# A change to a kernel

A Trainium2 kernel in Tile for eight cores. Each change is traced through the code before it is run; then its result is given, and at the end why.

## The inputs

From the reference program:

~~~python
kernel_name = 'mk_adaln_d2_jaxref_r8_6ee58f'
~~~

The reference program's inputs, by name, type and shape, before any split over the cores:

~~~text
L0_attn_x_bld: bfloat16 [32, 256, 128]
L0_attn_Wq: bfloat16 [128, 16, 64]
L0_attn_Wkv_down: bfloat16 [128, 32]
L0_attn_Wk_up: bfloat16 [32, 16, 64]
L0_attn_Wv_up: bfloat16 [32, 16, 64]
L0_attn_Wout: bfloat16 [16, 64, 128]
L0_ffn_sg_w: bfloat16 [256, 128]
L0_ffn_su_w: bfloat16 [256, 128]
L0_ffn_sd_w: bfloat16 [128, 256]
L0_ffn_router_w: bfloat16 [8, 128]
L0_ffn_routing_bias: bfloat16 [8]
L0_ffn_wg: bfloat16 [8, 256, 128]
L0_ffn_wu: bfloat16 [8, 256, 128]
L0_ffn_wd: bfloat16 [8, 128, 256]
L0_c: bfloat16 [32, 128]
L0_wmod: bfloat16 [128, 768]
L1_attn_W_z: bfloat16 [128, 128]
L1_attn_W_params: bfloat16 [96, 128]
L1_attn_conv_w: bfloat16 [128, 1, 4]
L1_attn_W_dt: bfloat16 [128, 64]
L1_attn_b_dt: bfloat16 [128]
L1_attn_A_log: bfloat16 [128, 16]
L1_attn_D: bfloat16 [128]
L1_attn_W_out: bfloat16 [128, 128]
L1_ffn_W_r: bfloat16 [128, 128]
L1_ffn_W_k: bfloat16 [128, 128]
L1_ffn_W_v: bfloat16 [128, 128]
L1_ffn_mu_r: bfloat16 [128]
L1_ffn_mu_k: bfloat16 [128]
L1_c: bfloat16 [32, 128]
L1_wmod: bfloat16 [128, 768]
~~~

## The kernel

This version passes the check below. Parts that the changes do not touch are left out, as marked.

~~~python
import contextlib
import math
import concourse.bass as bass
import concourse.tile as tile
from concourse import mybir
F32, F16, BF16 = mybir.dt.float32, mybir.dt.float16, mybir.dt.bfloat16
AF = mybir.ActivationFunctionType
ALU = mybir.AluOpType
AX = mybir.AxisListType
NB = 4
T = 256
NT = NB * T
ALL = [list(range(8))]
LIMIT = 75.0
def input_shard_spec():
    b = ("core_a", "core_b", "hbm")
    return {
        "L0_attn_x_bld": (b, None, None),
        "L0_c": (b, None),
        "L1_c": (b, None),
    }
def kernel(tc, ins, outs):
    nc = tc.nc
    ins = {k: v[:] for k, v in ins.items()}
    out = outs[0][:]
    V, S, G, PE, SP = nc.vector, nc.scalar, nc.gpsimd, nc.tensor, nc.sync
    with tc.tile_pool(name="const", bufs=1) as cp, \
         tc.tile_pool(name="work", bufs=2) as wp, \
         tc.tile_pool(name="ps1", bufs=2, space=bass.MemoryType.PSUM) as p1, \
         tc.tile_pool(name="ps2", bufs=2, space=bass.MemoryType.PSUM) as p2, \
         tc.tile_pool(name="psa", bufs=2, space=bass.MemoryType.PSUM) as pa, \
         tc.tile_pool(name="dram", bufs=1, space=bass.MemoryType.DRAM) as dp:
        p1state = {"n": 0, "only": None}
        def ps1(dt=F32):
            p1state["n"] += 1
            tag = p1state["only"] or "AB" + str(p1state["n"] % 2)
            return p1.tile([128, 512 if dt == F32 else 1024], dt, name="ps1", tag=tag, bufs=1)
        def psden():
            return p1.tile([128, 512], F32, name="psden", tag="AB1", bufs=1)
        def ps2(dt=F32):
            return p2.tile([128, 2, 512 if dt == F32 else 1024], dt, name="ps2", tag="ps2")
        def psa(dt=F32):
            return pa.tile([128, 512], dt, name="psa", tag="psa")
        def ct(shape, dt, name):
            return cp.tile(shape, dt, name=name)
        cT = ct([128, 8], BF16, "cT")
        xb = ct([128, 8, 128], BF16, "xb")
        xsrc = ins["L0_attn_x_bld"].rearrange("b (p t) d -> p b (t d)", t=2)
        xv = xb[:].rearrange("p (b t) d -> p b (t d)", t=2)
        with nc.allow_non_contiguous_dma(reason="tiny"):
            S.dma_start(out=cT[:, 0:4], in_=ins["L0_c"].rearrange("b d -> d b"))
            S.dma_start(out=cT[:, 4:8], in_=ins["L1_c"].rearrange("b d -> d b"))
        S.dma_start(out=xv[:, 0:2], in_=xsrc[:, 0:2])
        tc.keep_in_program_order(S.preload_act_table_set("natural_log_exp_and_others"))
        wkvd = ct([128, 32], BF16, "wkvd")
        wmod = [ct([128, 768], BF16, "wmod0"), ct([128, 768], BF16, "wmod1")]
        G.dma_start(out=wmod[0][:], in_=ins["L0_wmod"])
        G.dma_start(out=wmod[1][:], in_=ins["L1_wmod"])
        wout = ct([128, 8, 128], BF16, "wout")
        G.dma_start(out=wout[:], in_=ins["L0_attn_Wout"].rearrange("(g two) k o -> (two k) g o", two=2))
        def tr(name, src, shape):
            t = ct(shape, BF16, name)
            SP.dma_start_transpose(out=t[:], in_=src)
            return t
        wkT = tr("wkT", ins["L0_attn_Wk_up"].rearrange("c h k -> c (h k)"), [128, 8, 32])
        wqT = tr("wqT", ins["L0_attn_Wq"].rearrange("d h k -> d (h k)"), [128, 8, 128])
        SP.dma_start(out=wkvd[:], in_=ins["L0_attn_Wkv_down"])
        SP.dma_start(out=xv[:, 2:4], in_=xsrc[:, 2:4])
        wvT = tr("wvT", ins["L0_attn_Wv_up"].rearrange("c h k -> c (h k)"), [128, 8, 32])
        rwT = ct([128, 8], BF16, "rwT")
        rbias = ct([128, 8], BF16, "rbias")
        cw = ct([128, 4], BF16, "cw")
        wdt = ct([128, 64], BF16, "wdt")
        vecs = ct([128, 4], BF16, "vecs")
        alog = ct([128, 16], BF16, "alog")
        sgT = tr("sgT", ins["L0_ffn_sg_w"], [128, 256])
        suT = tr("suT", ins["L0_ffn_su_w"], [128, 256])
        sdT = tr("sdT", ins["L0_ffn_sd_w"], [128, 2, 128])
        with nc.allow_non_contiguous_dma(reason="tiny"):
            SP.dma_start(out=rwT[:], in_=ins["L0_ffn_router_w"].rearrange("e d -> d e"))
            SP.dma_start(out=rbias[:], in_=ins["L0_ffn_routing_bias"].partition_broadcast(128))
        wgT = tr("wgT", ins["L0_ffn_wg"].rearrange("e i h -> (e i) h"), [128, 2048])
        wuT = tr("wuT", ins["L0_ffn_wu"].rearrange("e i h -> (e i) h"), [128, 2048])
        wdT = tr("wdT", ins["L0_ffn_wd"].rearrange("e h i -> (e h) i"), [128, 2, 1024])
        with nc.allow_non_contiguous_dma(reason="tiny"):
            SP.dma_start(out=cw[:], in_=ins["L1_attn_conv_w"].rearrange("e o k -> e (o k)"))
            SP.dma_start(out=wdt[:], in_=ins["L1_attn_W_dt"])
            SP.dma_start(out=alog[:], in_=ins["L1_attn_A_log"])
            for i, k in enumerate(("L1_attn_b_dt", "L1_attn_D", "L1_ffn_mu_r", "L1_ffn_mu_k")):
                SP.dma_start(out=vecs[:, i:i + 1], in_=ins[k].rearrange("(d o) -> d o", o=1))
        wzT = tr("wzT", ins["L1_attn_W_z"], [128, 128])
        wpT = tr("wpT", ins["L1_attn_W_params"], [128, 96])
        woT = tr("woT", ins["L1_attn_W_out"], [128, 128])
        wrT = tr("wrT", ins["L1_ffn_W_r"], [128, 128])
        wkkT = tr("wkkT", ins["L1_ffn_W_k"], [128, 128])
        wvvT = tr("wvvT", ins["L1_ffn_W_v"], [128, 128])
        idf = ct([128, 128], F32, "idf")
        V.memset(idf[:], 0.0)
        G.affine_select(out=idf[:], in_=idf[:], compare_op=ALU.not_equal, fill=1.0, base=0,
                        pattern=[[-1, 128]], channel_multiplier=1)
        idh = ct([128, 128], F16, "idh")
        V.memset(idh[:], 0.0)
        G.affine_select(out=idh[:], in_=idh[:], compare_op=ALU.not_equal, fill=1.0, base=0,
                        pattern=[[-1, 128]], channel_multiplier=1)
# ... lines 105 to 117 left out
        G.affine_select(out=nlo16[:], in_=nlo16[:], compare_op=ALU.not_equal, fill=1.0, base=0,
                        pattern=[[-1, 4], [-32, 4]], channel_multiplier=1)
        V.reduce_sum(out=nlo[:], in_=nlo16[:].rearrange("p a b -> p (a b)"), axis=AX.X)
        V.tensor_scalar_add(out=nlo[:], in0=nlo[:], scalar1=-1.0)
        ebase = ct([128, 8], F32, "ebase")
        V.memset(ebase[:], math.e)
        mhalf = ct([128, 4], F32, "mhalf")
        V.memset(mhalf[:], -0.5)
        cf = ct([128, 8], F32, "cf")
        V.tensor_copy(out=cf[:], in_=cT[:])
        th = ct([128, 8], F32, "th")
        S.activation(out=th[:], in_=cf[:], func=AF.Exp, scale=-1.0)
        sc = ct([128, 8], F32, "sc")
        V.tensor_scalar_add(out=th[:], in0=th[:], scalar1=1.0)
        V.reciprocal(out=th[:], in_=th[:])
        V.tensor_tensor(out=sc[:], in0=cf[:], in1=th[:], op=ALU.mult)
# ... lines 134 to 139 left out
        mod = ct([128, 2, 6, 4], F32, "mod")
        pm = ps1()
        for l in range(2):
            for j in range(6):
# ... lines 144 to 146 left out
        V.reduce_sum(out=mod[:].rearrange("p l j b -> p (l j) b"), in_=pm[:, 0:144].rearrange("p (lj k b) -> p lj b k", k=3, b=4), axis=AX.X)
        modv = mod[:].rearrange("p l (h j) b -> p j (l h) b", j=3)
        V.tensor_scalar_add(out=modv[:, 1], in0=modv[:, 1], scalar1=1.0)
        gate = ct([128, 4, 4, 128], F32, "gate")
        def gates():
# ... lines 152 to 158 left out
            gscr = dp.tile([4, 4, 128], F32, name="gscr")
# ... lines 160 to 172 left out
        S.mul(out=wqk[:].rearrange("p (a g) m -> p a (g m)", a=2), in_=pq[:, :, 0:256], mul=0.125)
        wkv4 = ct([128, 4, 32], BF16, "wkv4")
        G.tensor_copy(out=wkv4[:], in_=wkvd[:].unsqueeze(1).broadcast_to([128, 4, 32]))
# ... lines 176 to 187 left out
        def ln(gr, src, dt=F16, act=False, ps=ps1):
            mv = wp.tile([128, 4, 2], F32, name="mv", tag="mv")
            for t in range(4):
                st = wp.tile([128, 6], F32, name="st", tag="st", bufs=4)
                V.bn_stats(out=st[:], in_=src[:, 4 * gr + t, :])
                V.bn_aggr(out=mv[:, t, :], in_=st[:])
            rs = wp.tile([128, 4], F32, name="rs", tag="rs")
            if act:
                S.activation(out=rs[:], in_=mv[:, :, 1], func=AF.Ln, bias=epst[:, 0:1])
                S.activation(out=rs[:], in_=rs[:], func=AF.Exp, scale=-0.5)
            else:
                G.tensor_scalar(out=rs[:], in0=mv[:, :, 1], scalar1=1e-5, scalar2=None, op0=ALU.add)
                G.tensor_tensor(out=rs[:], in0=rs[:], in1=mhalf[:], op=ALU.pow)
            xn = wp.tile([128, 4, 128], dt, name="xn", tag="xn" + str(dt), bufs=1 if dt == F32 else 2)
            for t in range(4):
                V.tensor_scalar(out=xn[:, t, :], in0=src[:, 4 * gr + t, :], scalar1=mv[:, t, 0:1],
                                scalar2=rs[:, t:t + 1], op0=ALU.subtract, op1=ALU.mult)
            def trans():
                pt = ps(dt)
                for t in range(4):
                    PE.transpose(out=pt[:, t * 128:(t + 1) * 128], in_=xn[:, t, :],
                                 identity=(idf if dt == F32 else idh)[:])
                return pt[:, 0:512]
            return trans
        def nat(ap):
            return ap.rearrange("d (p t) -> d t p", t=2)
        def tp(ap):
            return ap.rearrange("d (t p) -> d t p", t=2)
        def resid(gr, gi, ps, src):
            tmp = wp.tile([128, 2, 2, 128], F32, name="tmp", tag="tmp", bufs=1)
            xs = x[:, 4 * gr:4 * gr + 4, :].rearrange("p (b t) d -> p b t d", t=2)
            V.tensor_tensor(out=tmp[:], in0=ps.rearrange("p (b t d) -> p b t d", b=2, t=2),
                            in1=gate[:, gi, 2 * gr:2 * gr + 2].unsqueeze(2).broadcast_to([128, 2, 2, 128]), op=ALU.mult)
            V.tensor_tensor(out=x[:, 4 * gr:4 * gr + 4, :], in0=src[:, 4 * gr:4 * gr + 4, :],
                            in1=tmp[:].rearrange("p b t d -> p (b t) d"), op=ALU.add)
# ... lines 223 to 236 left out
        def qk(gr):
            tr_ = ln(gr, xb, act=True)
            yield
            pt = tr_()
            yield
            for b in (2 * gr, 2 * gr + 1):
                c0 = b * T
                if gr or b == 1:
                    V.tensor_scalar(out=nat(h1[:, c0:c0 + T]), in0=tp(pt[:, (b % 2) * T:(b % 2) * T + T]), scalar1=mod[:, 0, 1, b:b + 1],
                                    scalar2=mod[:, 0, 0, b:b + 1], op0=ALU.mult, op1=ALU.add)
                else:
                    S.activation(out=nat(h1[:, c0:c0 + T]), in_=tp(pt[:, (b % 2) * T:(b % 2) * T + T]), func=AF.Identity,
                                 scale=mod[:, 0, 1, b:b + 1], bias=mod[:, 0, 0, b:b + 1])
            yield
            c0 = gr * 512
            pl = ps1()
            PE.matmul(pl[:], lhsT=wkv4[:].rearrange("p a c -> p (a c)"), rhs=h1[:, c0:c0 + 512], start=True, stop=True)
            V.tensor_copy(out=latT[:, c0:c0 + 512], in_=pl[:])
            yield
            q_of(gr, 0)
            yield
            pl = ps1()
            for t in range(4):
                PE.matmul(pl[:, 32 * t:32 * t + 32], lhsT=h1[:, c0 + 128 * t:c0 + 128 * t + 128], rhs=wkvd[:],
                          start=True, stop=True)
            V.tensor_copy(out=lat[:, 4 * gr:4 * gr + 4, :].rearrange("p a c -> p (a c)"), in_=pl[:, 0:128])
            yield
            for g in range(1, 4):
                q_of(gr, g)
                yield
        marks = {}
        def attn_out(b):
            c0 = b * T
            po = ps1()
            for t in range(2):
                for g in range(4):
                    PE.matmul(po[:, t * 128:t * 128 + 128], lhsT=zT[:, g, c0 + t * 128:c0 + t * 128 + 128], rhs=w2[:, g, :],
                              start=(g == 0), stop=(g == 3))
            tmp = wp.tile([128, 2, 128], F32, name="tmpa", tag="tmp", bufs=1)
            V.tensor_tensor(out=tmp[:], in0=po[:, 0:256].rearrange("p (t d) -> p t d", t=2),
                            in1=gate[:, 0, b:b + 1].broadcast_to([128, 2, 128]), op=ALU.mult)
            V.tensor_tensor(out=x[:, 2 * b:2 * b + 2, :], in0=xb[:, 2 * b:2 * b + 2, :], in1=tmp[:], op=ALU.add)
            yield
        live, zds, zus, dens = {}, {}, {}, {}
        def attn_s(h):
            i, hh = h // 2, h % 2
            b, g = i // 4, i % 4
            c0 = b * T
            ps = ps2()
            for k in range(2):
                for j in range(2):
                    r = 32 * (hh * 2 + j)
                    if k == 0:
                        PE.matmul(ps[:, j, 0:256], lhsT=latT[r:r + 32, c0:c0 + 128], rhs=qT[r:r + 32, g, c0:c0 + T], start=True, stop=True)
                    else:
                        PE.matmul(ps[:, j, 256:384], lhsT=latT[r:r + 32, c0 + 128:c0 + 256], rhs=qT[r:r + 32, g, c0 + 128:c0 + T], start=True, stop=True)
            return ps
        def attn_e(h, ps):
            pp = wp.tile([128, 2, 512], BF16, name="pp", tag="pp", bufs=6)
            marks["e"] = S.activation(out=pp[:, :, 0:384], in_=ps[:, :, 0:384], func=AF.Exp)
            dg = pp[:].rearrange("p j (k q) -> p j k q", q=256)[:, :, :, 0:128]
            marks["sel"] = G.affine_select(out=dg, in_=dg, compare_op=ALU.is_ge, fill=0.0, base=0,
                                           pattern=[[0, 2], [0, 2], [1, 128]], channel_multiplier=-1)
            live.setdefault(h // 2, []).append(pp)
        def attn_pv(i, k):
            b, g = i // 4, i % 4
            if k == 0:
                if g == 0:
                    dens[b] = psden()
                ps, o = dens[b], 0
            else:
                if g % 2 == 0:
                    zds[b] = psa()
                    PE.matmul(zds[b][:], lhsT=xb[:, 0, :], rhs=xb[:, 0:4, :], start=True, stop=True)
                ps, o = zds[b], (g % 2) * 256
            for t in range(2):
                for r in range(4):
                    lh = lat[:, 2 * b + t, :] if k else oh[:, g, :]
                    src = live[i][r // 2][:, r % 2, 0:256] if t == 0 else live[i][r // 2][:, r % 2, 256:384]
                    if k:
                        PE.matmul(ps[32 * r:32 * r + 32, o + t * 128:o + 256], lhsT=lh, rhs=src, start=(t == 0), stop=(t == 1))
                    else:
                        PE.matmul(ps[32 * r:32 * r + 32, t * 128:256], lhsT=lh, rhs=src, start=(g == 0 and t == 0), stop=(g == 3 and t == 1),
                                  skip_group_check=True)
            if k and g % 2:
                zu = wp.tile([128, 2, 256], F32, name="zu", tag="a", bufs=4)
                marks["zu"] = V.tensor_copy(out=zu[:].rearrange("p a q -> p (a q)"), in_=ps[:])
                zus[b, g // 2] = zu
            if k:
                live.pop(i)
        def norm(b):
            c0 = b * T
            rd = wp.tile([128, 256], F32, name="rd", tag="rd", bufs=1)
            S.activation(out=rd[:], in_=dens[b][:, 0:256], func=AF.Ln)
            marks["rd"] = S.activation(out=rd[:], in_=rd[:], func=AF.Exp, scale=-1.0)
            rh = wp.tile([128, 2, 256], BF16, name="rh", tag="rh", bufs=1)
            V.tensor_copy(out=rh[:, 0], in_=rd[:])
            V.scalar_tensor_tensor(out=rh[:, 1], in0=rh[:, 0], scalar=nlo[:, 0:1], in1=rd[:], op0=ALU.mult, op1=ALU.add)
            yield
            yield
            yield
            for a in range(2):
                pr = ps1()
                for g in range(2):
                    PE.matmul(pr[:, g * 256:g * 256 + 256], lhsT=sel[:, 2 * a + g].rearrange("p r d -> p (r d)"), rhs=rh[:, 1], start=True, stop=True)
                v = lambda ap: ap.rearrange("p g (q t) -> p g t q", t=2)
                marks["z"] = V.tensor_tensor(out=zT[:, 2 * a:2 * a + 2, c0:c0 + T].rearrange("p g (t q) -> p g t q", t=2),
                                             in0=v(zus[b, a][:]), in1=v(pr[:].rearrange("p (g q) -> p g q", g=2)), op=ALU.mult)
                yield
        blk = ct([128, 4], F32, "blk")
        V.memset(blk[:], 1.0)
        G.affine_select(out=blk[:], in_=blk[:], compare_op=ALU.is_ge, fill=0.0, base=0, pattern=[[-32, 4]], channel_multiplier=1)
        G.affine_select(out=blk[:], in_=blk[:], compare_op=ALU.is_ge, fill=0.0, base=31, pattern=[[32, 4]], channel_multiplier=-1)
# ... lines 350 to 352 left out
        def bound(gr):
            c0 = gr * 512
            for g in range(4):
                V.tensor_reduce(out=aq[:, gr, g], in_=qT[:, g, c0:c0 + 512].rearrange("p (b t) -> p b t", b=2), op=ALU.max, axis=AX.X,
                                apply_absolute_value=True)
                yield
            sq = wp.tile([128, 4, 32], F32, name="sq", tag="sq", bufs=1)
            lt = lat[:, 4 * gr:4 * gr + 4, :]
            V.tensor_tensor(out=sq[:], in0=lt, in1=lt, op=ALU.mult)
            V.reduce_sum(out=l2m[:, 4 * gr:4 * gr + 4], in_=sq[:], axis=AX.X)
            yield
        def bound_flag():
            aqf = aq[:].rearrange("p a g b -> p (a g b)")
            V.tensor_tensor(out=aqf, in0=aqf, in1=aqf, op=ALU.mult)
            lm = ct([128, 1], F32, "lm")
            V.reduce_max(out=lm[:], in_=l2m[:], axis=AX.X)
            yield
            yield
            pb = ps1()
            PE.matmul(pb[0:4, 0:16], lhsT=blk[:], rhs=aqf, start=True, stop=True)
            qm = ct([4, 1], F32, "qm")
            V.reduce_max(out=qm[:], in_=pb[0:4, 0:16], axis=AX.X)
            yield
            yield
            pb = ps1()
            PE.matmul(pb[0:1, 0:128], lhsT=lm[:], rhs=idf[:], start=True, stop=True)
            PE.matmul(pb[0:1, 128:132], lhsT=qm[:], rhs=idf[0:4, 0:4], start=True, stop=True)
            b2 = ct([1, 2], F32, "b2")
            V.reduce_max(out=b2[:, 0:1], in_=pb[0:1, 0:128], axis=AX.X)
            V.reduce_max(out=b2[:, 1:2], in_=pb[0:1, 128:132], axis=AX.X)
            V.tensor_tensor(out=b2[:, 0:1], in0=b2[:, 0:1], in1=b2[:, 1:2], op=ALU.mult)
            V.tensor_scalar(out=flag[:], in0=b2[:, 0:1], scalar1=LIMIT * LIMIT, scalar2=None, op0=ALU.is_le)
        def slow_attn(b, g):
            fl = lambda ap: ap.rearrange("p a c -> p (a c)")
            qs = wp.tile([128, 256], F16, name="qs", tag="qs", bufs=1)
            ls = wp.tile([128, 256], F16, name="ls", tag="ls", bufs=1)
            la = wp.tile([128, 64], F16, name="la", tag="la", bufs=1)
            V.tensor_copy(out=qs[:], in_=fl(qT)[:, bass.ds(g * NT + b * T, T)])
            V.tensor_copy(out=ls[:], in_=latT[:, bass.ds(b * T, T)])
            V.tensor_copy(out=la[:], in_=fl(lat[:])[:, bass.ds(b * 64, 64)])
            z = psa()
            for t in range(2):
                n = 128 * (t + 1)
                sb = wp.tile([128, 4, 256], F32, name="sb", tag="sb", bufs=1)
                for a in range(2):
                    ps = ps2()
                    for j in range(2):
                        r = 32 * (2 * a + j)
                        PE.matmul(ps[:, j, 0:n], lhsT=qs[r:r + 32, 128 * t:128 * t + 128], rhs=ls[r:r + 32, 0:n], start=True, stop=True)
                    V.tensor_copy(out=sb[:, 2 * a:2 * a + 2, 0:n], in_=ps[:, :, 0:n])
                dg = sb[:, :, 128 * t:128 * t + 128]
                G.affine_select(out=dg, in_=dg, compare_op=ALU.is_ge, fill=-3e38, base=0, pattern=[[0, 4], [-1, 128]], channel_multiplier=1)
                mx = wp.tile([128, 4], F32, name="mx", tag="mx", bufs=1)
                V.reduce_max(out=mx[:], in_=sb[:, :, 0:n], axis=AX.X)
                V.tensor_tensor(out=sb[:, :, 0:n], in0=sb[:, :, 0:n], in1=mx[:].unsqueeze(2).broadcast_to([128, 4, n]), op=ALU.subtract)
                S.activation(out=sb[:, :, 0:n], in_=sb[:, :, 0:n], func=AF.Exp)
                V.reduce_sum(out=mx[:], in_=sb[:, :, 0:n], axis=AX.X)
                V.reciprocal(out=mx[:], in_=mx[:])
                p16 = wp.tile([128, 4, 256], F16, name="p16", tag="sl")
                V.tensor_tensor(out=p16[:, :, 0:n], in0=sb[:, :, 0:n], in1=mx[:].unsqueeze(2).broadcast_to([128, 4, n]), op=ALU.mult)
                for k in range(t + 1):
                    pt = ps1(F16)
                    for r in range(4):
                        PE.transpose(out=pt[:, r * 128:r * 128 + 128], in_=p16[:, r, k * 128:k * 128 + 128], identity=idh[:])
                    pT = wp.tile([128, 512], F16, name="pT", tag="xe", bufs=3)
                    V.tensor_copy(out=pT[:], in_=pt[:, 0:512])
                    for r in range(4):
                        PE.matmul(z[32 * r:32 * r + 32, 128 * t:128 * t + 128], lhsT=la[:, 32 * k:32 * k + 32], rhs=pT[:, r * 128:r * 128 + 128],
                                  start=(k == 0), stop=(k == t))
            V.tensor_copy(out=tp(qs[:]), in_=nat(z[:, 0:256]))
            V.tensor_copy(out=fl(zT)[:, bass.ds(g * NT + b * T, T)], in_=qs[:])
        h2 = ct([128, NT], F16, "h2")
        wscr = dp.tile([2, 8, 512], F16, name="wscr")
        cscr = dp.tile([2, 16, 512], F16, name="cscr")
        cB = ct([128, 2, 16, 512], F16, "cB")
        rw32 = ct([128, 8], F32, "rw32")
        rb32 = ct([128, 8], F32, "rb32")
        NE = 9
        def router(gr):
            c0 = gr * 512
            tr_ = ln(gr, x, F32, act=(gr == 0))
            yield
            yield
            pt = tr_()
            yield
            h32 = wp.tile([128, 512], F32, name="h32", tag="h32", bufs=1)
            for b in (2 * gr, 2 * gr + 1):
                o = (b % 2) * T
                V.tensor_scalar(out=h32[:, o:o + T], in0=pt[:, o:o + T], scalar1=mod[:, 0, 4, b:b + 1], scalar2=mod[:, 0, 3, b:b + 1],
                                op0=ALU.mult, op1=ALU.add)
            V.tensor_copy(out=h2[:, c0:c0 + 512], in_=h32[:])
            yield
            pl = ps1()
            for t in range(4):
                PE.matmul(pl[:, t * 8:t * 8 + 8], lhsT=h32[:, t * 128:(t + 1) * 128], rhs=rw32[:], start=True, stop=True)
            yield
            lg = wp.tile([128, 4, 8], F32, name="lg", tag="lg")
            V.tensor_tensor(out=lg[:], in0=pl[:, 0:32].rearrange("p (t e) -> p t e", t=4),
                            in1=rb32[:].unsqueeze(1).broadcast_to([128, 4, 8]), op=ALU.add)
            m12 = wp.tile([128, 2, 4], F32, name="m12", tag="m12")
            V.reduce_max(out=m12[:, 0], in_=lg[:], axis=AX.X)
            ge1 = wp.tile([128, 4, 8], F32, name="ge1", tag="ge1")
            l2 = wp.tile([128, 4, 8], F32, name="l2", tag="l2")
            fl = lambda a: a[:].rearrange("p a b -> p (a b)")
            bc = lambda v: v.unsqueeze(2).broadcast_to([128, 4, 8])
            V.tensor_tensor(out=ge1[:], in0=lg[:], in1=bc(m12[:, 0]), op=ALU.is_ge)
            V.scalar_tensor_tensor(out=fl(l2), in0=fl(ge1), scalar=-1e30, in1=fl(lg), op0=ALU.mult, op1=ALU.add)
            V.reduce_max(out=m12[:, 1], in_=l2[:], axis=AX.X)
            V.tensor_tensor(out=l2[:], in0=l2[:], in1=bc(m12[:, 1]), op=ALU.is_ge)
            m12f = m12[:].rearrange("p a b -> p (a b)")
            V.tensor_scalar_mul(out=m12f, in0=m12f, scalar1=-1.0)
            if gr == 0:
                S.activation(out=m12f, in_=m12f, func=AF.Exp)
            else:
                G.tensor_tensor(out=m12f, in0=ebase[:], in1=m12f, op=ALU.pow)
            V.tensor_scalar_add(out=m12f, in0=m12f, scalar1=1.0)
            V.reciprocal(out=m12f, in_=m12f)
            sm = wp.tile([128, 4], F32, name="sm", tag="sm")
            V.tensor_tensor(out=sm[:], in0=m12[:, 0], in1=m12[:, 1], op=ALU.add)
            V.reciprocal(out=sm[:], in_=sm[:])
            V.tensor_tensor(out=m12[:], in0=m12[:], in1=sm[:].unsqueeze(1).broadcast_to([128, 2, 4]), op=ALU.mult)
            V.tensor_tensor(out=ge1[:], in0=ge1[:], in1=bc(m12[:, 0]), op=ALU.mult)
            V.tensor_tensor(out=l2[:], in0=l2[:], in1=bc(m12[:, 1]), op=ALU.mult)
            wt = wp.tile([128, 8, 4], F16, name="wt", tag="wt")
            V.tensor_tensor(out=wt[:].rearrange("p e t -> p t e"), in0=ge1[:], in1=l2[:], op=ALU.add)
            yield
            yield
            yield
            yield
            pw_ = ps1(F16)
            PE.transpose(out=pw_[0:32, 0:128], in_=wt[:].rearrange("p e t -> p (e t)"), identity=idh[:])
            wr = wp.tile([32, 128], F16, name="wr", tag="wr")
            V.tensor_copy(out=wr[:], in_=pw_[0:32, 0:128])
            SP.dma_start(out=wscr[gr].rearrange("e (t p) -> (e t) p", t=4), in_=wr[:])
            for q in range(4):
                SP.dma_start(out=cB[:, gr, 2 * q:2 * q + 2, :], in_=wscr[gr, 2 * q:2 * q + 2, :].partition_broadcast(128))
            yield
        def experts(gr):
            acc = psa()
            c0 = gr * 512
            hx = h2[:, c0:c0 + 512]
            W, sls, hes = {}, {}, {}
            def gate_up(e):
                if e == 0:
                    W[e] = sgT[:], suT[:], sdT[:], hx
                else:
                    o = (e - 1) * 256
                    xet = wp.tile([128, 512], F16, name="xe", tag="xe", bufs=3)
                    marks["xe"] = G.tensor_tensor(out=xet[:], in0=cB[:, gr, e - 1, :], in1=hx, op=ALU.mult)
                    W[e] = wgT[:, o:o + 256], wuT[:, o:o + 256], wdT[:, :, (e - 1) * 128:e * 128], xet[:]
                pg = ps2()
                sls[e] = wp.tile([128, 2, 512], F16, name="sl", tag="sl")
                for j in range(2):
                    PE.matmul(pg[:, j, :], lhsT=W[e][0][:, j * 128:(j + 1) * 128], rhs=hx, start=True, stop=True)
                marks["silu"] = S.activation(out=sls[e][:], in_=pg[:], func=AF.Silu)
            def up(e):
                hes[e] = wp.tile([128, 2, 512], F16, name="he", tag="he", bufs=3)
                for j in range(2):
                    pu = ps1()
                    marks["pe"] = PE.matmul(pu[:], lhsT=W[e][1][:, j * 128:(j + 1) * 128], rhs=W[e][3], start=True, stop=True)
                    marks["dve"] = V.tensor_tensor(out=hes[e][:, j, :], in0=pu[:], in1=sls[e][:, j, :], op=ALU.mult)
            def down(e):
                for t in range(4):
                    for j in range(2):
                        PE.matmul(acc[:, t * 128:(t + 1) * 128], lhsT=hes[e][:, j, t * 128:(t + 1) * 128], rhs=W[e][2][:, j, :],
                                  start=(e == 0 and t == 0 and j == 0), stop=(e == NE - 1 and j == 1), skip_group_check=True)
            gate_up(0)
            for e in range(NE):
                if e + 1 < NE:
                    gate_up(e + 1)
                up(e)
                if e:
                    down(e - 1)
                yield
            down(NE - 1)
            resid(gr, 1, acc[:], x)
        h3 = ct([128, NB, T + 3], F16, "h3")
        dcw = ct([128, 4, 128], F16, "dcw")
        wdtT = ct([64, 128], BF16, "wdtT")
        vf = ct([128, 4], F32, "vf")
        A = ct([128, 16], F32, "A")
        dgA = ct([128, 16, 128], BF16, "dgA")
        dgM = ct([128, 16, 128], BF16, "dgM")
        wrA = ct([128, 2, 128], F16, "wrA")
        wkA = ct([128, 2, 128], F16, "wkA")
        h4 = ct([128, NB, T + 1], F16, "h4")
        def ssm_consts():
            V.memset(h3[:, :, 0:3], 0.0)
            V.memset(h4[:, :, 0:1], 0.0)
            idb = ct([128, 128], BF16, "idb")
            V.tensor_copy(out=idb[:], in_=idh[:])
            yield
            pt = ps1(BF16)
            PE.transpose(out=pt[0:64, 0:128], in_=wdt[:], identity=idb[:])
            V.tensor_copy(out=wdtT[:], in_=pt[0:64, 0:128])
            yield
            V.tensor_copy(out=vf[:], in_=vecs[:])
            S.activation(out=A[:], in_=alog[:], func=AF.Exp)
            V.tensor_scalar_mul(out=A[:], in0=A[:], scalar1=-1.0)
            mk = ct([128, 16], F32, "mk")
            V.tensor_scalar(out=mk[:], in0=A[:], scalar1=-1e-5, scalar2=None, op0=ALU.is_gt)
            rA = ct([128, 16], F32, "rA")
            V.tensor_scalar_add(out=rA[:], in0=A[:], scalar1=1e-10)
            V.scalar_tensor_tensor(out=rA[:], in0=mk[:], scalar=-1.0, in1=rA[:], op0=ALU.mult, op1=ALU.add)
            V.reciprocal(out=rA[:], in_=rA[:])
            nm = ct([128, 16], F32, "nm")
            V.tensor_scalar(out=nm[:], in0=mk[:], scalar1=-1.0, scalar2=1.0, op0=ALU.mult, op1=ALU.add)
            V.tensor_tensor(out=rA[:], in0=rA[:], in1=nm[:], op=ALU.mult)
            omu = ct([128, 2], F32, "omu")
            V.tensor_scalar(out=omu[:], in0=vf[:, 2:4], scalar1=-1.0, scalar2=1.0, op0=ALU.mult, op1=ALU.add)
            bi = lambda n: idb[:].unsqueeze(1).broadcast_to([128, n, 128])
            bs = lambda v, n: v.unsqueeze(2).broadcast_to([128, n, 128])
            G.tensor_tensor(out=dcw[:], in0=bi(4), in1=bs(cw[:], 4), op=ALU.mult)
            yield
            for q in range(4):
                o = slice(4 * q, 4 * q + 4)
                G.tensor_tensor(out=dgA[:, o], in0=bi(4), in1=bs(rA[:, o], 4), op=ALU.mult)
                G.tensor_tensor(out=dgM[:, o], in0=bi(4), in1=bs(mk[:, o], 4), op=ALU.mult)
                yield
            for i, (wa, w) in enumerate(((wrA, wrT), (wkA, wkkT))):
                G.tensor_scalar(out=wa[:, 0, :], in0=w[:], scalar1=vf[:, 2 + i:3 + i], scalar2=0.0, op0=ALU.mult, op1=ALU.add)
                G.tensor_scalar(out=wa[:, 1, :], in0=w[:], scalar1=omu[:, i:i + 1], scalar2=0.0, op0=ALU.mult, op1=ALU.add)
        sz = ct([128, NT], F16, "sz")
        u = ct([128, NT], F16, "u")
        uS = ct([128, NB, T], F16, "uS")
        dtS = ct([128, NB, T], F32, "dtS")
        dtu = ct([128, NB, T], BF16, "dtu")
        ut = ct([64, NT], F16, "ut")
        cTs = ct([16, NT], F16, "cTs")
        def fl2(ap):
            return ap.rearrange("p b t -> p (b t)")
        def ssm_pre(gr, ps):
            c0 = gr * 512
            B = slice(2 * gr, 2 * gr + 2)
            tr_ = ln(gr, x, ps=ps)
            yield
            pt = tr_()
            for b in (2 * gr, 2 * gr + 1):
                o = (b % 2) * T
                S.activation(out=nat(h3[:, b, 3:]), in_=tp(pt[:, o:o + T]), func=AF.Identity, scale=mod[:, 1, 1, b:b + 1], bias=mod[:, 1, 0, b:b + 1])
            yield
            pc = ps()
            for k in range(4):
                PE.matmul(pc[:], lhsT=dcw[:, k, :], rhs=h3[:, B, k:k + T], start=(k == 0), stop=(k == 3))
            S.activation(out=u[:, c0:c0 + 512], in_=pc[:], func=AF.Silu)
            pp_ = ps()
            PE.matmul(pp_[0:64, :], lhsT=wpT[:, 0:64], rhs=h3[:, B, 3:], start=True, stop=True)
            V.tensor_copy(out=ut[:, c0:c0 + 512], in_=pp_[0:64, :])
            yield
            pz = ps()
            PE.matmul(pz[:], lhsT=wzT[:], rhs=h3[:, B, 3:], start=True, stop=True)
            S.activation(out=sz[:, c0:c0 + 512], in_=pz[:], func=AF.Silu)
            pd = ps()
            PE.matmul(pd[:], lhsT=wdtT[:], rhs=ut[:, c0:c0 + 512], start=True, stop=True)
            pdr = pd[:].rearrange("p (b t) -> p b t", b=2)
            S.activation(out=dtS[:, B, 1:], in_=pdr[:, :, 0:T - 1], func=AF.Softplus, bias=vf[:, 0:1])
            S.activation(out=dtS[:, B, 0:1], in_=pdr[:, :, 0:1], func=AF.Softplus, bias=vf[:, 0:1])
            u2 = u[:, c0:c0 + 512].rearrange("p (b t) -> p b t", b=2)
            V.tensor_copy(out=uS[:, B, 1:], in_=u2[:, :, 0:T - 1])
            V.tensor_copy(out=uS[:, B, 0:1], in_=u2[:, :, 0:1])
            G.tensor_tensor(out=dtu[:, B], in0=dtS[:, B], in1=uS[:, B], op=ALU.mult)
            yield
            pcT = ps()
            PE.matmul(pcT[0:16, :], lhsT=wpT[:, 80:96], rhs=h3[:, B, 3:], start=True, stop=True)
            V.tensor_copy(out=cTs[:, c0:c0 + 512], in_=pcT[0:16, :])
            SP.dma_start(out=cscr[gr], in_=cTs[:, c0:c0 + 512])
            for q in range(4):
                SP.dma_start(out=cB[:, gr, q * 4:q * 4 + 4, :], in_=cscr[gr, q * 4:q * 4 + 4, :].partition_broadcast(128))
            yield
        yg = ct([128, NT], F16, "yg")
        def ssm(gr):
            c0 = gr * 512
            B = slice(2 * gr, 2 * gr + 2)
            y = psa()
            live2 = {}
            pfs = {}
            def front(n):
                a = wp.tile([128, 2, T], F32, name="a", tag="a", bufs=4)
                S.activation(out=a[:], in_=dtS[:, B], func=AF.Exp, scale=A[:, n:n + 1])
                ee = wp.tile([128, 2, T], F16, name="ee", tag="ee", bufs=3)
                marks["act"] = S.activation(out=ee[:], in_=a[:], func=AF.Copy, bias=-1.0)
                fa = wp.tile([128, 2, T], F16, name="fa", tag="fa", bufs=3)
                marks["pool"] = G.tensor_tensor(out=fa[:], in0=ee[:], in1=uS[:, B], op=ALU.mult)
                if n % 2 == 0:
                    pfs[n // 2] = ps2()
                pf = pfs[n // 2][:, n % 2, :]
                PE.matmul(pf, lhsT=dgA[:, n, :], rhs=fl2(fa[:]), start=True, stop=False)
                marks["pe"] = PE.matmul(pf, lhsT=dgM[:, n, :], rhs=fl2(dtu[:, B]), start=False, stop=True)
                live2[n] = a, pf
            def back(n):
                a, pf = live2.pop(n)
                hs = wp.tile([128, 2, T], F16, name="hs", tag="hs", bufs=3)
                for b in range(2):
                    V.tensor_tensor_scan(out=hs[:, b, :], data0=a[:, b, :], data1=pf[:, b * T:b * T + T],
                                         initial=0.0, op0=ALU.mult, op1=ALU.add)
                hc = wp.tile([128, 2, T], F16, name="hc", tag="hc", bufs=3)
                marks["dve"] = V.tensor_tensor(out=fl2(hc[:]), in0=fl2(hs[:]), in1=cB[:, gr, n, :], op=ALU.mult)
                PE.matmul(y[:], lhsT=idh[:], rhs=fl2(hc[:]), start=(n == 0), stop=(n == 15))
            front(0)
            front(1)
            for n in range(16):
                if n + 2 < 16:
                    front(n + 2)
                back(n)
                yield
            ysb = wp.tile([128, 512], F32, name="ysb", tag="ysb", bufs=1)
            V.scalar_tensor_tensor(out=ysb[:], in0=u[:, c0:c0 + 512], scalar=vf[:, 1:2], in1=y[:], op0=ALU.mult, op1=ALU.add)
            for b in range(2):
                V.tensor_tensor(out=tp(yg[:, c0 + b * T:c0 + b * T + T]), in0=nat(ysb[:, b * T:b * T + T]),
                                in1=nat(sz[:, c0 + b * T:c0 + b * T + T]), op=ALU.mult)
        mine = ct([128, 2, 2, 256], BF16, "mine")
        every = qz
        def tail(gr):
            c0 = gr * 512
            B = slice(2 * gr, 2 * gr + 2)
            po = ps1()
            for t in range(4):
                PE.matmul(po[:, t * 128:(t + 1) * 128], lhsT=yg[:, c0 + t * 128:c0 + t * 128 + 128], rhs=woT[:], start=True, stop=True)
            resid(gr, 2, po[:], x)
            yield
            tr_ = ln(gr, x)
            yield
            pt = tr_()
            for b in (2 * gr, 2 * gr + 1):
                o = (b % 2) * T
                S.activation(out=nat(h4[:, b, 1:]), in_=tp(pt[:, o:o + T]), func=AF.Identity, scale=mod[:, 1, 4, b:b + 1], bias=mod[:, 1, 3, b:b + 1])
            yield
            pk, pr_ = ps1(), ps1()
            for i in range(2):
                PE.matmul(pk[:], lhsT=wkA[:, i, :], rhs=h4[:, B, 1 - i:T + 1 - i], start=(i == 0), stop=(i == 1))
            for b in range(2):
                for t in range(2):
                    for i in range(2):
                        PE.matmul(pr_[:, b * T + t * 128:b * T + t * 128 + 128], lhsT=h4[:, 2 * gr + b, 1 - i + t:T + 1 - i:2], rhs=wrA[:, i, :],
                                  start=(i == 0), stop=(i == 1))
            ka = wp.tile([128, 512], F16, name="ka", tag="ka", bufs=1)
            S.activation(out=ka[:], in_=pk[:], func=AF.Relu)
            k2 = wp.tile([128, 512], F16, name="k2", tag="k2", bufs=1)
            for b in range(2):
                o = b * T
                V.tensor_tensor(out=tp(k2[:, o:o + T]), in0=nat(ka[:, o:o + T]), in1=nat(ka[:, o:o + T]), op=ALU.mult)
            tr_ = wp.tile([128, 512], F32, name="tr_", tag="tr_", bufs=1)
            S.activation(out=tr_[:], in_=pr_[:], func=AF.Tanh, scale=0.5)
            rg = wp.tile([128, 2, 2, 128], F32, name="rg", tag="rg", bufs=1)
            v4 = lambda ap: ap.rearrange("p (b t d) -> p b t d", b=2, t=2)
            for b in range(2):
                V.scalar_tensor_tensor(out=rg[:, b], in0=v4(tr_[:])[:, b], scalar=1.0,
                                       in1=gate[:, 3, 2 * gr + b].unsqueeze(1).broadcast_to([128, 2, 128]), op0=ALU.add, op1=ALU.mult)
            yield
            pv = ps1()
            for t in range(4):
                PE.matmul(pv[:, t * 128:(t + 1) * 128], lhsT=k2[:, t * 128:(t + 1) * 128], rhs=wvvT[:], start=True, stop=True)
            V.tensor_tensor(out=rg[:], in0=rg[:], in1=v4(pv[:]), op=ALU.mult)
            V.tensor_tensor(out=mine[:, gr].rearrange("p b (t d) -> p (b t) d", t=2), in0=rg[:].rearrange("p b t d -> p (b t) d"),
                            in1=x[:, 4 * gr:4 * gr + 4, :], op=ALU.add)
            send(gr)
            yield
        def send(gr):
            with tc.collective(replica_groups=ALL, shared_outs=[every[:, gr]], sems=1) as cc:
                (recv,) = cc.sems
                inc = cc.remote_dma_broadcast_einops(every[:, gr], mine[:, gr], remote_sem=recv, repeat="R p b d -> S p R b d")
                cc.wait_inc(recv, inc, acquire=[every[:, gr]])
            for b in range(2):
                SP.dma_start(out=out.rearrange("(r b) (p t) d -> b p r (t d)", b=NB, t=2)[2 * gr + b], in_=every[:, gr, :, b, :])
        def weave(main, filler=None, at=()):
            for i, _ in enumerate(main):
                if filler is not None and i in at:
                    next(filler, None)
            if filler is not None:
                for _ in filler:
                    pass
        def drain(g):
            for _ in g:
                pass
        ET = mybir.EngineType
        drain(qk(0))
        p1state["only"] = "AB0"
        gates()
        make_w2()
        warm = psa()
        for _ in range(22):
            PE.matmul(warm[:], lhsT=xb[:, 0, :], rhs=xb[:, 0:4, :], start=True, stop=True)
        for _ in range(2):
            PE.matmul(warm[:], lhsT=h1[:, 0:128], rhs=h1[:, 0:512], start=True, stop=True)
        fill = {h: [] for h in range(40)}
        def place(gen, hs):
            for h in hs:
                fill[h].append(gen)
        def bflag():
            V.tensor_copy(out=rw32[:], in_=rwT[:])
            V.tensor_copy(out=rb32[:], in_=rbias[:])
            yield from bound(0)
            yield from bound(1)
            yield from bound_flag()
            yield
        def after(gen, ms):
            while True:
                with contextlib.ExitStack() as es:
                    for m in ms:
                        es.enter_context(tc.issue_after(marks[m].ins))
                    if next(gen, 0) == 0:
                        return
                yield
        norms = [norm(b) for b in range(NB)]
        outs_ = [attn_out(b) for b in range(NB)]
        rt0 = router(0)
        place(qk(1), range(1, 12))
        for b in range(3):
            place(norms[b], range(8 * b + 11, 8 * b + 17))
            place(outs_[b], range(8 * b + 18, 8 * b + 20))
        place(after(bflag(), ["zu"]), range(12, 32))
        place(rt0, range(28, 35))
        with tc.manual_schedule(engines={ET.PE}):
            pss = {0: attn_s(0), 1: attn_s(1)}
            for h in range(35):
                if h < 32:
                    attn_e(h, pss.pop(h))
                if h >= 3:
                    attn_pv((h - 3) // 2, (h - 3) % 2)
                for gen in fill[h]:
                    next(gen, None)
                if h < 5:
                    for _ in range((3, 3, 3, 2, 1)[h]):
                        PE.matmul(warm[:], lhsT=xb[:, 0, :], rhs=xb[:, 0:4, :], start=True, stop=True)
                if h + 2 < 32:
                    pss[h + 2] = attn_s(h + 2)
        tc.mark_branch_hint_location("exact", hint=0)
        drain(norms[3])
        drain(rt0)
        fr = nc.values_load(flag[0:1, 0:1], min_val=0, max_val=1)
        with tc.If(fr == 0, label="exact"):
            with tc.For_i(0, NB) as b:
                with tc.For_i(0, 4) as g:
                    slow_attn(b, g)
            for b in range(3):
                drain(attn_out(b))
            drain(router(0))
        p1state["only"] = None
        drain(outs_[3])
        with tc.issue_after(marks["sel"].ins):
            for gr in range(2):
                G.memset(every[:, gr, 0, 0, 0:1], 0.0)
        sc_ = after(ssm_consts(), ["xe", "silu", "dve"])
        rt1 = router(1)
        ex0 = experts(0)
        for i in range(12):
            next(rt1, None)
            if i % 3 == 2:
                next(ex0, None)
        drain(rt1)
        weave(ex0, sc_, at=(0, 1, 2, 3, 4, 5, 6, 7, 8))
        weave(experts(1), ssm_pre(0, psa), at=(1, 2, 3, 4, 5))
        weave(ssm(0), ssm_pre(1, ps1), at=(1, 2, 3, 4, 5))
        weave(ssm(1), tail(0), at=(2, 4, 6, 8, 10))
        for _ in tail(1):
            pass
~~~

## The check

Each version is built for the chip and then run in the instruction-level simulator with its race detector on. The run must end, and the outputs must be finite and agree with the reference within bounds. A version can fail by a data race, a semaphore race, a deadlock, NaN or inf, wrong values, a read of memory that it has not written, or a refusal by the build. The simulator fills memory that was never written with NaN and refuses most reads of bytes that still belong to an earlier tile. Tile gives a tile its slot at its first write; tiles of one tag take their slots in the order in which the code first writes them, while other ready work may be reordered; a deadlock over slots is found when the kernel is built.

## Change 1, to the kernel above

~~~diff
--- before.py
+++ after.py
@@ -51,6 +51,9 @@
             S.dma_start(out=cT[:, 0:4], in_=ins["L0_c"].rearrange("b d -> d b"))
             S.dma_start(out=cT[:, 4:8], in_=ins["L1_c"].rearrange("b d -> d b"))
         S.dma_start(out=xv[:, 0:2], in_=xsrc[:, 0:2])
+        alog = ct([128, 16], BF16, "alog")
+        with nc.allow_non_contiguous_dma(reason="tiny"):
+            S.dma_start(out=alog[:], in_=ins["L1_attn_A_log"])
         tc.keep_in_program_order(S.preload_act_table_set("natural_log_exp_and_others"))
         wkvd = ct([128, 32], BF16, "wkvd")
         wmod = [ct([128, 768], BF16, "wmod0"), ct([128, 768], BF16, "wmod1")]
@@ -72,7 +75,6 @@
         cw = ct([128, 4], BF16, "cw")
         wdt = ct([128, 64], BF16, "wdt")
         vecs = ct([128, 4], BF16, "vecs")
-        alog = ct([128, 16], BF16, "alog")
         sgT = tr("sgT", ins["L0_ffn_sg_w"], [128, 256])
         suT = tr("suT", ins["L0_ffn_su_w"], [128, 256])
         sdT = tr("sdT", ins["L0_ffn_sd_w"], [128, 2, 128])
@@ -85,7 +87,6 @@
         with nc.allow_non_contiguous_dma(reason="tiny"):
             SP.dma_start(out=cw[:], in_=ins["L1_attn_conv_w"].rearrange("e o k -> e (o k)"))
             SP.dma_start(out=wdt[:], in_=ins["L1_attn_W_dt"])
-            SP.dma_start(out=alog[:], in_=ins["L1_attn_A_log"])
             for i, k in enumerate(("L1_attn_b_dt", "L1_attn_D", "L1_ffn_mu_r", "L1_ffn_mu_k")):
                 SP.dma_start(out=vecs[:, i:i + 1], in_=ins[k].rearrange("(d o) -> d o", o=1))
         wzT = tr("wzT", ins["L1_attn_W_z"], [128, 128])
@@ -333,8 +334,6 @@
             V.tensor_copy(out=rh[:, 0], in_=rd[:])
             V.scalar_tensor_tensor(out=rh[:, 1], in0=rh[:, 0], scalar=nlo[:, 0:1], in1=rd[:], op0=ALU.mult, op1=ALU.add)
             yield
-            yield
-            yield
             for a in range(2):
                 pr = ps1()
                 for g in range(2):
@@ -428,20 +427,21 @@
         rw32 = ct([128, 8], F32, "rw32")
         rb32 = ct([128, 8], F32, "rb32")
         NE = 9
-        def router(gr):
+        h32 = ct([128, 512], F32, "h32")
+        def router_a(gr, act):
             c0 = gr * 512
-            tr_ = ln(gr, x, F32, act=(gr == 0))
+            tr_ = ln(gr, x, F32, act=act)
             yield
             yield
             pt = tr_()
             yield
-            h32 = wp.tile([128, 512], F32, name="h32", tag="h32", bufs=1)
             for b in (2 * gr, 2 * gr + 1):
                 o = (b % 2) * T
                 V.tensor_scalar(out=h32[:, o:o + T], in0=pt[:, o:o + T], scalar1=mod[:, 0, 4, b:b + 1], scalar2=mod[:, 0, 3, b:b + 1],
                                 op0=ALU.mult, op1=ALU.add)
             V.tensor_copy(out=h2[:, c0:c0 + 512], in_=h32[:])
             yield
+        def router_b(gr):
             pl = ps1()
             for t in range(4):
                 PE.matmul(pl[:, t * 8:t * 8 + 8], lhsT=h32[:, t * 128:(t + 1) * 128], rhs=rw32[:], start=True, stop=True)
@@ -461,10 +461,7 @@
             V.tensor_tensor(out=l2[:], in0=l2[:], in1=bc(m12[:, 1]), op=ALU.is_ge)
             m12f = m12[:].rearrange("p a b -> p (a b)")
             V.tensor_scalar_mul(out=m12f, in0=m12f, scalar1=-1.0)
-            if gr == 0:
-                S.activation(out=m12f, in_=m12f, func=AF.Exp)
-            else:
-                G.tensor_tensor(out=m12f, in0=ebase[:], in1=m12f, op=ALU.pow)
+            G.tensor_tensor(out=m12f, in0=ebase[:], in1=m12f, op=ALU.pow)
             V.tensor_scalar_add(out=m12f, in0=m12f, scalar1=1.0)
             V.reciprocal(out=m12f, in_=m12f)
             sm = wp.tile([128, 4], F32, name="sm", tag="sm")
@@ -536,17 +533,11 @@
         wrA = ct([128, 2, 128], F16, "wrA")
         wkA = ct([128, 2, 128], F16, "wkA")
         h4 = ct([128, NB, T + 1], F16, "h4")
-        def ssm_consts():
+        idb = ct([128, 128], BF16, "idb")
+        def ssm_early():
             V.memset(h3[:, :, 0:3], 0.0)
             V.memset(h4[:, :, 0:1], 0.0)
-            idb = ct([128, 128], BF16, "idb")
             V.tensor_copy(out=idb[:], in_=idh[:])
-            yield
-            pt = ps1(BF16)
-            PE.transpose(out=pt[0:64, 0:128], in_=wdt[:], identity=idb[:])
-            V.tensor_copy(out=wdtT[:], in_=pt[0:64, 0:128])
-            yield
-            V.tensor_copy(out=vf[:], in_=vecs[:])
             S.activation(out=A[:], in_=alog[:], func=AF.Exp)
             V.tensor_scalar_mul(out=A[:], in0=A[:], scalar1=-1.0)
             mk = ct([128, 16], F32, "mk")
@@ -558,20 +549,29 @@
             nm = ct([128, 16], F32, "nm")
             V.tensor_scalar(out=nm[:], in0=mk[:], scalar1=-1.0, scalar2=1.0, op0=ALU.mult, op1=ALU.add)
             V.tensor_tensor(out=rA[:], in0=rA[:], in1=nm[:], op=ALU.mult)
+            yield
+            for n in range(16):
+                V.tensor_scalar_mul(out=dgA[:, n, :], in0=idb[:], scalar1=rA[:, n:n + 1])
+                V.tensor_scalar_mul(out=dgM[:, n, :], in0=idb[:], scalar1=mk[:, n:n + 1])
+                if n % 4 == 3:
+                    yield
+        def ssm_late():
+            pt = ps1(BF16)
+            PE.transpose(out=pt[0:64, 0:128], in_=wdt[:], identity=idb[:])
+            V.tensor_copy(out=wdtT[:], in_=pt[0:64, 0:128])
+            V.tensor_copy(out=vf[:], in_=vecs[:])
             omu = ct([128, 2], F32, "omu")
             V.tensor_scalar(out=omu[:], in0=vf[:, 2:4], scalar1=-1.0, scalar2=1.0, op0=ALU.mult, op1=ALU.add)
-            bi = lambda n: idb[:].unsqueeze(1).broadcast_to([128, n, 128])
-            bs = lambda v, n: v.unsqueeze(2).broadcast_to([128, n, 128])
-            G.tensor_tensor(out=dcw[:], in0=bi(4), in1=bs(cw[:], 4), op=ALU.mult)
-            yield
-            for q in range(4):
-                o = slice(4 * q, 4 * q + 4)
-                G.tensor_tensor(out=dgA[:, o], in0=bi(4), in1=bs(rA[:, o], 4), op=ALU.mult)
-                G.tensor_tensor(out=dgM[:, o], in0=bi(4), in1=bs(mk[:, o], 4), op=ALU.mult)
+            yield
+            cwf = ct([128, 4], F32, "cwf")
+            V.tensor_copy(out=cwf[:], in_=cw[:])
+            for k in range(4):
+                V.tensor_scalar_mul(out=dcw[:, k, :], in0=idb[:], scalar1=cwf[:, k:k + 1])
+            yield
+            for i, (wa, w) in enumerate(((wrA, wrT), (wkA, wkkT))):
+                V.tensor_scalar_mul(out=wa[:, 0, :], in0=w[:], scalar1=vf[:, 2 + i:3 + i])
+                V.tensor_scalar_mul(out=wa[:, 1, :], in0=w[:], scalar1=omu[:, i:i + 1])
                 yield
-            for i, (wa, w) in enumerate(((wrA, wrT), (wkA, wkkT))):
-                G.tensor_scalar(out=wa[:, 0, :], in0=w[:], scalar1=vf[:, 2 + i:3 + i], scalar2=0.0, op0=ALU.mult, op1=ALU.add)
-                G.tensor_scalar(out=wa[:, 1, :], in0=w[:], scalar1=omu[:, i:i + 1], scalar2=0.0, op0=ALU.mult, op1=ALU.add)
         sz = ct([128, NT], F16, "sz")
         u = ct([128, NT], F16, "u")
         uS = ct([128, NB, T], F16, "uS")
@@ -605,8 +605,16 @@
             pd = ps()
             PE.matmul(pd[:], lhsT=wdtT[:], rhs=ut[:, c0:c0 + 512], start=True, stop=True)
             pdr = pd[:].rearrange("p (b t) -> p b t", b=2)
-            S.activation(out=dtS[:, B, 1:], in_=pdr[:, :, 0:T - 1], func=AF.Softplus, bias=vf[:, 0:1])
-            S.activation(out=dtS[:, B, 0:1], in_=pdr[:, :, 0:1], func=AF.Softplus, bias=vf[:, 0:1])
+            sa_ = wp.tile([128, 2, T], F32, name="sa", tag="a", bufs=4)
+            sr_ = wp.tile([128, 2, T], F32, name="sr", tag="a", bufs=4)
+            S.activation(out=sa_[:], in_=pdr, func=AF.Abs, bias=vf[:, 0:1])
+            S.activation(out=sr_[:], in_=pdr, func=AF.Relu, bias=vf[:, 0:1])
+            yield
+            tc.keep_in_program_order(S.preload_act_table_set("natural_log_exp_and_others"))
+            S.activation(out=sa_[:], in_=sa_[:], func=AF.Exp, scale=-1.0)
+            S.activation(out=sa_[:], in_=sa_[:], func=AF.Ln, bias=1.0)
+            G.tensor_tensor(out=dtS[:, B, 1:], in0=sa_[:, :, 0:T - 1], in1=sr_[:, :, 0:T - 1], op=ALU.add)
+            G.tensor_tensor(out=dtS[:, B, 0:1], in0=sa_[:, :, 0:1], in1=sr_[:, :, 0:1], op=ALU.add)
             u2 = u[:, c0:c0 + 512].rearrange("p (b t) -> p b t", b=2)
             V.tensor_copy(out=uS[:, B, 1:], in_=u2[:, :, 0:T - 1])
             V.tensor_copy(out=uS[:, B, 0:1], in_=u2[:, :, 0:1])
@@ -743,8 +751,6 @@
             V.tensor_copy(out=rb32[:], in_=rbias[:])
             yield from bound(0)
             yield from bound(1)
-            yield from bound_flag()
-            yield
         def after(gen, ms):
             while True:
                 with contextlib.ExitStack() as es:
@@ -755,13 +761,14 @@
                 yield
         norms = [norm(b) for b in range(NB)]
         outs_ = [attn_out(b) for b in range(NB)]
-        rt0 = router(0)
+        ra0 = router_a(0, True)
         place(qk(1), range(1, 12))
         for b in range(3):
-            place(norms[b], range(8 * b + 11, 8 * b + 17))
-            place(outs_[b], range(8 * b + 18, 8 * b + 20))
-        place(after(bflag(), ["zu"]), range(12, 32))
-        place(rt0, range(28, 35))
+            place(norms[b], (8 * b + 9, 8 * b + 13, 8 * b + 15))
+            place(outs_[b], (8 * b + 17,))
+        place(after(ssm_early(), ["zu"]), (8, 10, 12, 14, 16))
+        place(after(bflag(), ["zu"]), (18, 18, 19, 19, 20, 20, 22, 22, 24, 24))
+        place(ra0, (27, 32, 33, 34))
         with tc.manual_schedule(engines={ET.PE}):
             pss = {0: attn_s(0), 1: attn_s(1)}
             for h in range(35):
@@ -776,33 +783,33 @@
                         PE.matmul(warm[:], lhsT=xb[:, 0, :], rhs=xb[:, 0:4, :], start=True, stop=True)
                 if h + 2 < 32:
                     pss[h + 2] = attn_s(h + 2)
-        tc.mark_branch_hint_location("exact", hint=0)
         drain(norms[3])
-        drain(rt0)
+        drain(bound_flag())
         fr = nc.values_load(flag[0:1, 0:1], min_val=0, max_val=1)
-        with tc.If(fr == 0, label="exact"):
+        with tc.If(fr == 0):
             with tc.For_i(0, NB) as b:
                 with tc.For_i(0, 4) as g:
                     slow_attn(b, g)
             for b in range(3):
                 drain(attn_out(b))
-            drain(router(0))
+            drain(router_a(0, False))
         p1state["only"] = None
+        rb0, ra1, rb1 = router_b(0), router_a(1, False), router_b(1)
+        ex0, ex1 = experts(0), experts(1)
+        next(rb0)
         drain(outs_[3])
+        next(ex0)
+        drain(rb0)
         with tc.issue_after(marks["sel"].ins):
             for gr in range(2):
                 G.memset(every[:, gr, 0, 0, 0:1], 0.0)
-        sc_ = after(ssm_consts(), ["xe", "silu", "dve"])
-        rt1 = router(1)
-        ex0 = experts(0)
-        for i in range(12):
-            next(rt1, None)
-            if i % 3 == 2:
-                next(ex0, None)
-        drain(rt1)
-        weave(ex0, sc_, at=(0, 1, 2, 3, 4, 5, 6, 7, 8))
-        weave(experts(1), ssm_pre(0, psa), at=(1, 2, 3, 4, 5))
-        weave(ssm(0), ssm_pre(1, ps1), at=(1, 2, 3, 4, 5))
+        next(ex0)
+        drain(ra1)
+        next(ex0)
+        drain(rb1)
+        weave(ex0, after(ssm_late(), ["xe", "silu", "dve"]), at=(0, 1, 2, 3))
+        weave(ex1, ssm_pre(0, psa), at=(1, 2, 3, 4, 5, 6))
+        weave(ssm(0), ssm_pre(1, ps1), at=(1, 2, 3, 4, 5, 6))
         weave(ssm(1), tail(0), at=(2, 4, 6, 8, 10))
         for _ in tail(1):
             pass
~~~

### Trace

1. The hunks in order.
 - `alog`: its tile and DMA move from the SP queue to the ACT queue, early.
 - `norm`: two bare yields go.
 - `router` splits into `router_a(gr, act)` and `router_b(gr)`. `h32` becomes a const tile, and the `m12f` exponential always runs on GpSimd by `pow`.
 - `ssm_consts` splits into `ssm_early` and `ssm_late`. `idb` is hoisted, the diagonal products move to VectorE, and `cwf` is new.
 - `ssm_pre`: Softplus becomes Abs, Relu, Exp, Ln and an add, through two tiles of tag `"a"`, with one more yield.
 - `bflag` loses `bound_flag`, which is drained later.
 - The placements of norms, outs, early constants and router are renumbered.
 - After the loop: the hint and label go, `router_a(0, False)` runs in the If, and `router_b`, `router_a(1)` and the experts are called in a new order.

2. `alog`. The tile is written by `S.dma_start(out=alog[:], ...)` and first read by `S.activation(out=A[:], in_=alog[:], func=AF.Exp)` in `ssm_early`, traced at h = 8. The DMA is traced before that, so Tile attaches the wait. Only one `alog` tile remains.

3. `norm` against its new places. For b = 0 the nexts come at h = 9, 13 and 15. `dens[0]` takes its last matmul in `attn_pv(3, 0)`, where (h-3)//2 = 3 gives h = 9, and that call precedes the fill loop. `zus[0,0]` comes from i = 1, k = 1 at h = 6, and `zus[0,1]` from i = 3, k = 1 at h = 10. The a = 0 part runs at 13 and the a = 1 part at 15. `outs_[0]` follows at 17. For b = 2 the numbers are 25, 29, 31 and 33, all below 35. The next `psden()` on `AB1` is at h = 8b+11, after the `Ln` that reads `dens[b]` at 8b+9. Nothing is read ahead of its producer here.

4. `ssm_early`. There are five yields: one after `rA`, then at n = 3, 7, 11 and 15. Five nexts at 8, 10, 12, 14 and 16 trace all sixteen diagonals. `marks["zu"]` exists from h = 6. The scalars `rA[:, n:n+1]` and `mk[:, n:n+1]` are fp32 [128, 1], and `idb` to `dgA` is bf16 in SBUF, so VectorE may take them. `idb` is copied from `idh` first.

5. `bflag` has 5 + 5 yields, and ten nexts are placed at 18 to 24. `qk(1)` has nine yields and eleven nexts at 1 to 11, so `lat` and `qT` for gr = 1 are traced before `bound(1)`. `rw32` and `rb32` are copied on the first next at h = 18. `drain(bound_flag())` then writes `flag` before `values_load`.

6. `router_a(0, True)` has four yields and four nexts at 27, 32, 33 and 34. `outs_[1]` at h = 25 has written `x` for batch 1. The transpose is traced at 33 and the `h32` and `h2` writes at 34. At 33 `outs_[2]` precedes it in the list, so tag `AB0` passes from one to the other in code order with the consumer traced already.

7. `h32` as one tile. `router_b(0)` reads it in the first `next(rb0)`; `router_a(1)` writes it in `drain(ra1)`, later; `router_b(1)` reads it afterwards. The order read, write, read is tracked as an ordinary dependency.

8. The sequence after the If: `next(rb0)`, `drain(outs_[3])`, `next(ex0)`, `drain(rb0)`. How far does `next(rb0)` go? `router_b` runs `pl = ps1()`, four matmuls into `pl[:, t * 8:t * 8 + 8]`, and then meets `yield`. Everything from `lg` onward, including `wt`, `wscr` and `SP.dma_start(out=cB[:, gr, 2 * q:2 * q + 2, :], ...)`, lies beyond that yield and beyond four further yields. So after this call no write of `cB` has been traced.

9. What does the first `next(ex0)` trace? `experts(0)` runs `gate_up(0)`, which uses `sgT`, `suT`, `sdT` and `hx` and no `cB`. The loop then starts with e = 0, and `if e + 1 < NE: gate_up(e + 1)` is 1 < 9, so `gate_up(1)` runs before the first yield. It traces `G.tensor_tensor(out=xet[:], in0=cB[:, gr, e - 1, :], in1=hx, op=ALU.mult)` with gr = 0 and e - 1 = 0, which is a read of `cB[:, 0, 0, :]`, 512 fp16 per partition. Then `up(0)` and the yield follow.

10. Could another line write `cB[:, 0, 0, :]` earlier? `cB = ct([128, 2, 16, 512], F16, "cB")` is a const tile, created after `slow_attn`. Its writers are the `wscr` broadcast in the router and the `cscr` broadcast in `ssm_pre`. The latter is first traced in `weave(ex1, ssm_pre(0, psa), ...)`, much later. Previously the whole `router(0)`, `cB` included, was drained before any `next(ex0)`; here the If body also runs only `router_a(0, False)`, so neither branch fills it. No left-out stretch lies after the creation of `cB`.

11. Can Tile's tracking repair the order? Dependencies follow the traced access order, so the read in step 9 has no producer. The later DMA from `drain(rb0)` becomes a write that must follow that read. The GpSimd multiply therefore reads bytes that no instruction has written, on every schedule. Even if execution carried on, expert 1 of group 0 would take those contents into `xet`, `up(1)` and `acc`.

12. The second `next(ex0)` comes after `drain(rb0)` and reads `cB[:, 0, 1, :]`, already written. `ex1` first runs after `drain(rb1)`. Only the first expert slice of group 0 is affected.

13. Remaining: `ssm_pre`. `sa_` and `sr_` take two of four slots of tag `"a"`, while after a trip of `ssm(0)` the tiles for n+1 and n+2 hold the other two. `front(n+3)` then waits for the scans of `back(n+1)`, whose `a` and `pf` are already produced, so no cycle shows. The adds have SBUF operands only, which GpSimd needs, since the Trainium skill's PSUM page bars it from PSUM.

14. `ssm_late` has four yields in a weave with places 0 to 3, and `dcw`, `wrA` and `wkA` are complete before `ssm_pre(0)`.

15. Weighing: the certain fault is the read of `cB[:, 0, 0, :]` ahead of its writers, met as soon as that GpSimd multiply is handled. Nothing found earlier fails. NaN would be the consequence downstream, but the unwritten read itself comes first. The forecast is a refused read of memory never written.

Verdict before the run: it reads memory that it has not written, or goes out of bounds (chance of passing: 3 in 100).

### Result

The version read memory that it had not written, or went out of bounds.

~~~text
concourse.bass_interp.WorkerFailure: Worker process crashed during simulation: 1 (exit code 1), 2 (exit code 1), 3 (exit code 1), 4 (exit code 1), 5 (exit code 1), 6 (exit code 1), 7 (exit code 1), 8 (exit code 1)
Worker 1 raised RuntimeError: Attempt to read data for sbuf tensor cB_278 (id: 61) accessed memory that's uninitialized
(The other workers' errors are in this exception's `raised`, and on stderr.)
~~~

## Trying a fix

Steps 8 to 11 found this fault. The tensor `cB_278` of the message is `cB`, read uninitialized by `gate_up(1)` in the first `next(ex0)`, before `drain(rb0)` traces its DMAs. A repair must trace those writes first; swapping the two calls suffices.

~~~diff
--- before.py
+++ after.py
@@ -799,6 +799,6 @@
         next(rb0)
         drain(outs_[3])
+        drain(rb0)
         next(ex0)
-        drain(rb0)
         with tc.issue_after(marks["sel"].ins):
             for gr in range(2):
~~~

After the swap all four `cB` DMAs of group 0 precede every read by `experts(0)`, and `drain(rb1)` still precedes `ex1`. The tile `pl` is also read before `up(0)` takes both `AB` tags, so slot pressure does not rise. No tile is added. What remains is a fault the early crash hid, such as a tolerance miss from the rewritten softplus or a race in the recast tail; the traced order shows none. Chance of passing: 88 in 100.

The patched version passed the check.

The run confirms that the swap removes the refused read; the patched version was not run on a chip. It cures the fault, because the read of `cB` now has a traced producer. It gives up tracing the shared expert's `gate_up(0)` and `up(0)` before the tail of `router_b(0)`. Another place is `experts`: a `yield` between `gate_up(0)` and its loop would keep `gate_up(0)` early. That variant was not run.

## Why change 1 failed

Tile orders accesses as they are traced, so a read traced before any write of its bytes has no producer, and the simulator refuses most reads of memory that was never written, this one among them. The first half of the rule is how Tile tracks accesses, and the two runs, which differ only in the order of two calls, bear it out; the second is in the check's text and the message. Before the change, `drain(rt0)` completed `router(0)` ahead of any `next(ex0)`.

A chip would be harmed too: by the code, expert 1 of group 0 would multiply leftover bytes into `xet`, then `up(1)` and `acc`. That was not run.

The trace in hindsight. The forecast was right. Steps 8 to 11 decided it.

Recounted: `router_b` has one yield and then four before the `cB` DMA; `norm` has three yields for nexts at 9, 13 and 15; `ssm_early` has five; `bflag` has ten; `ssm_late` has four.

One detail of step 8 is false: `lg` and `wt` lie behind the first yield only, and the four further yields come after `wt`; the transpose into `pw_`, the copy into `wr` and the `wscr` and `cB` DMAs lie behind all five. Its conclusion, that no write of `cB` has been traced, stands.

The patched version passes, which for this check agrees with steps 3 to 7 and with the slot use of tag `"a"` in step 13, though no run tested those hunks alone. The deciding steps did not rest on left-out lines; step 5 takes it from the left-out `q_of` that `qT` is written there. No second fault showed.

To carry over. When a generator that fills a buffer is split and interleaved with its consumer, count how far each `next` runs on both sides, including prefetch such as `gate_up(e + 1)`, and check that the write is traced before the consumer's first read.
